# A change to a kernel

A Trainium2 kernel in Tile for eight cores. Each change is traced through the code before it is run; then its result is given, and at the end why.

## The inputs

From the reference program:

~~~python
kernel_name = 'mk_sandwich_d1_jaxref_r8_d74506'
~~~

The reference program's inputs, by name, type and shape, before any split over the cores:

~~~text
L0_attn_x: bfloat16 [16, 256, 128]
L0_attn_w_qkv: bfloat16 [384, 128]
L0_attn_b_qkv: bfloat16 [384]
L0_attn_w_o: bfloat16 [128, 128]
L0_attn_b_o: bfloat16 [128]
L0_ffn_Wqkv: bfloat16 [384, 128]
L0_ffn_bqkv: bfloat16 [384]
L0_ffn_Wo: bfloat16 [128, 128]
L0_ffn_bo: bfloat16 [128]
L0_ffn_g1: bfloat16 [128]
L0_ffn_be1: bfloat16 [128]
L0_ffn_g2: bfloat16 [128]
L0_ffn_be2: bfloat16 [128]
L0_ffn_Wg: bfloat16 [8, 128]
L0_ffn_W1: bfloat16 [8, 128, 512]
L0_ffn_b1: bfloat16 [8, 512]
L0_ffn_W2: bfloat16 [8, 512, 128]
L0_ffn_b2: bfloat16 [8, 128]
~~~

## The kernel

This version passes the check below. Parts that the changes do not touch are left out, as marked.

~~~python
from contextlib import ExitStack
import ml_dtypes
import numpy as np
import concourse.bass as bass
import concourse.tile as tile
from concourse import mybir
from concourse.kernels.custom_comms.mesh import tile_mesh_allgather_device, tile_mesh_alltoall_device
F32 = mybir.dt.float32
BF16 = mybir.dt.bfloat16
F16 = mybir.dt.float16
ALU = mybir.AluOpType
AF = mybir.ActivationFunctionType
AX = mybir.AxisListType
EPS = 1e-5
GROUPS = [list(range(8))]
LN_EXP_SET = 6
LEAD = 5
CAP = 64
def input_shard_spec():
    return {"L0_attn_x": (("core_a", "core_b", "hbm"), None, None)}
def _consts():
    p = np.arange(128)
    eye = np.eye(128)
    pos = p % 8
    bf = np.zeros((128, 7, 128), np.float32)
    bf[:, 0] = eye
    bf[:, 1] = eye - 1.0 / 128
    bf[:, 2] = p[:, None] < p[None, :]
    bf[:, 3] = 1.0
    for r in range(8):
        bf[r, 4] = pos == r
        bf[r, 5] = -30000.0 * (pos != r)
    blk = np.zeros((128, 8, 64), np.float32)
    for r in range(8):
        blk[r, r] = 1.0
    for e in range(2):
        bf[e, 6, 64 * e : 64 * e + 64] = 1.0
    base = np.zeros((128, 2, 8), np.float32)
    base[0] = float(CAP) * np.arange(8)
    bf = np.concatenate([bf.reshape(128, -1), blk.reshape(128, -1), base.reshape(128, -1)], 1)
    f32 = np.zeros((128, 128 + 4 + 4 + 16 + 16), np.float32)
    f32[:, 0:128] = eye - 1.0 / 128
# ... lines 43 to 45 left out
    f32[:, 136:152] = np.tile(float(CAP) * np.arange(8), 2)[None, :]
    f32[:, 152:168] = np.tile(8.0 - np.arange(8), 2)[None, :]
    h = np.zeros((128, 512 + 256), np.float16)
    h[:, :512] = np.arange(512)[None, :]
    h[:, 512:640] = eye
    h[:, 640:768] = 1.0
    return bf.astype(ml_dtypes.bfloat16), f32, h
def kernel(tc: tile.TileContext, ins: dict, outs: list) -> None:
    nc = tc.nc
# ... lines 55 to 57 left out
    cb_d = nc.inline_tensor(cb_np, name="cb")
    cf_d = nc.inline_tensor(cf_np, name="cf")
    ch_d = nc.inline_tensor(ch_np, name="ch")
    V, A, G, T = nc.vector, nc.scalar, nc.gpsimd, nc.tensor
    with (
        tc.tile_pool(name="const", bufs=1) as cp,
        tc.tile_pool(name="work", bufs=1) as wk,
        tc.tile_pool(name="rot", bufs=3) as rot,
        tc.tile_pool(name="psa", bufs=2, space=bass.MemoryType.PSUM) as psa,
        tc.tile_pool(name="psp", bufs=1, space=bass.MemoryType.PSUM) as psp,
        ExitStack() as st1,
    ):
# ... lines 70 to 75 left out
        psb = st1.enter_context(tc.tile_pool(name="psb", bufs=2, space=bass.MemoryType.PSUM))
        def acc(dt=F32, n=512):
            return psa.tile([128, n], dt, name="acc", tag="acc")
        def bank(which, dt=F32, n=512):
            return psp.tile([128, n], dt, name=which, tag=which)
        def wt(shape, dt, name):
            return wk.tile(shape, dt, name=name)
        x0 = wt([128, 4, 128], BF16, "x0")
        nc.sync.dma_start(out=x0[:].rearrange("p b d -> p (b d)"), in_=x[:, :, :].rearrange("s (n b) d -> (s n) (b d)", b=4))
        cb = cp.tile([128, cb_np.shape[1]], BF16, name="cb")
        nc.scalar.dma_start(out=cb[:, 0:256], in_=cb_d[:, 0:256])
        ident, cen, tri, ones_b, mskl, mskr = (cb[:, 128 * k : 128 * k + 128] for k in range(6))
        blk = cb[:, 896 : 896 + 512]
        base16 = cb[:, 1408:1424]
        blkT = cb[:, 768:896]
        wq1 = cp.tile([128, 3, 128], BF16, name="wq1")
        nc.scalar.dma_start(out=wq1[:], in_=ins["L0_attn_w_qkv"][:, :].rearrange("(t p) d -> p t d", p=128))
        brow = cp.tile([12, 128], BF16, name="brow")
        nc.sync.dma_start(out=brow[0:3, :], in_=ins["L0_attn_b_qkv"][:].rearrange("(t p) -> t p", p=128))
        cf = cp.tile([128, cf_np.shape[1]], F32, name="cf")
        G.dma_start(out=cf[:, 128:], in_=cf_d[:, 128:])
        wo1 = cp.tile([128, 128], BF16, name="wo1")
        nc.scalar.dma_start(out=wo1[:], in_=ins["L0_attn_w_o"][:, :])
        nc.sync.dma_start(out=brow[3:6, :], in_=ins["L0_ffn_bqkv"][:].rearrange("(t p) -> t p", p=128))
        wq2 = cp.tile([128, 3, 128], BF16, name="wq2")
        G.dma_start(out=wq2[:], in_=ins["L0_ffn_Wqkv"][:, :].rearrange("(t p) d -> p t d", p=128))
        wo2 = cp.tile([128, 128], BF16, name="wo2")
        G.dma_start(out=wo2[:], in_=ins["L0_ffn_Wo"][:, :])
        wg = cp.tile([8, 128], BF16, name="wg")
        G.dma_start(out=wg[:], in_=ins["L0_ffn_Wg"][:, :])
        G.dma_start(out=cf[:, 0:128], in_=cf_d[:, 0:128])
# ... lines 107 to 109 left out
        gb = cp.tile([128, 4, 128], BF16, name="gb")
        for k, nm in enumerate(("L0_ffn_g1", "L0_ffn_be1", "L0_ffn_g2", "L0_ffn_be2")):
            nc.sync.dma_start(out=gb[:, k, :], in_=ins[nm][:].partition_broadcast(128))
        ch = cp.tile([128, ch_np.shape[1]], F16, name="ch")
        nc.sync.dma_start(out=ch[:], in_=ch_d[:, :])
        iota, ident16, ones16 = ch[:, 0:512], ch[:, 512:640], ch[:, 640:768]
        b1p = cp.tile([128, 4, 128], BF16, name="b1p")
        G.memset(b1p[:], 0.0)
        nc.sync.dma_start(out=b1p[0:8, :, :], in_=ins["L0_ffn_b1"][:, :].rearrange("(k e) (c f) -> (e c) k f", e=2, c=4))
        b2p = cp.tile([128, 4, 128], BF16, name="b2p")
        G.memset(b2p[:], 0.0)
        nc.sync.dma_start(out=b2p[0:2, :, :], in_=ins["L0_ffn_b2"][:, :].rearrange("(k e) d -> e k d", e=2))
        w1 = cp.tile([128, 8, 512], BF16, name="w1")
        nc.sync.dma_start(out=w1[:], in_=ins["L0_ffn_W1"][:, :, :].rearrange("e d f -> d e f"))
        w2 = cp.tile([128, 32, 128], BF16, name="w2")
        nc.sync.dma_start(out=w2[:], in_=ins["L0_ffn_W2"][:, :, :].rearrange("e (c p) d -> p (e c) d", p=128))
        epsc = cp.tile([128, 1], F32, name="epsc")
        V.memset(epsc[:], EPS)
        def moments(src, n, name):
            st = wt([128, n, 6], F32, name + "_st")
            mv = wt([128, n, 2], F32, name + "_mv")
            for b in range(n):
                V.bn_stats(out=st[:, b, :], in_=src[:, b, :])
            for b in range(n):
                V.bn_aggr(out=mv[:, b, :], in_=st[:, b, :])
            return mv
        def rstd(mv, n, name, between=None):
            ln = wt([128, n], F32, name + "_ln")
            rs = wt([128, n], F32, name + "_rs")
            A.activation(out=ln[:], in_=mv[:, :, 1], func=AF.Ln, bias=epsc[:])
            if between:
                between()
            A.activation(out=rs[:], in_=ln[:], func=AF.Exp, scale=-0.5)
            return rs
        def stats(src, n, name):
            mv = moments(src, n, name)
            return mv, rstd(mv, n, name)
        def norm(eng, dst, src, mv, rs, b):
            eng.tensor_scalar(
                out=dst, in0=src, scalar1=mv[:, b, 0:1], scalar2=rs[:, b : b + 1], op0=ALU.subtract, op1=ALU.mult
            )
        turn = iter(range(100))
        def crit(dt=F32, n=512):
            return bank("po%d" % (next(turn) % 2), dt, n)
        a32 = wt([128, 4, 128], F32, "a32")
        a16 = wt([128, 4, 128], BF16, "a16")
        alo = wt([128, 2, 128], BF16, "alo")
        def cpt(shape, dt, name):
            return cp.tile(shape, dt, name=name)
# ... lines 159 to 221 left out
        kT = wt([128, 512], BF16, "kT")
        qb = wt([128, 512], BF16, "qb")
        q4 = wt([128, 4, 512], BF16, "q4")
        vA = wt([128, 4, 16, 9], BF16, "vA")
# ... lines 226 to 228 left out
        wq1T = cp.tile([128, 3, 128], BF16, name="wq1T")
        bc1 = cp.tile([128, 3], F32, name="bc1")
        pieces = prep()
        pqk = {}
        def masked_q(cs):
            for k in range(4):
                V.tensor_scalar(out=q4[:, k, cs], in0=qb[:, cs], scalar1=cf[:, 128 + k : 129 + k], scalar2=None, op0=ALU.mult)
        def qk(s, pq, pk):
            cs = slice(256 * s, 256 * s + 256)
            T.matmul(pq[:, 0:256], lhsT=wq1T[:, 0, :], rhs=aT[:, cs], start=True, stop=True)
            T.matmul(pk[:, 0:256], lhsT=wq1T[:, 1, :], rhs=aT[:, cs], start=True, stop=True)
            A.activation(out=kT[:, cs], in_=pk[:, 0:256], func=AF.Identity, bias=bc1[:, 1:2])
            V.tensor_scalar(out=qb[:, cs], in0=pq[:, 0:256], scalar1=bc1[:, 0:1], scalar2=None, op0=ALU.add)
        def values(s):
            pv = acc()
            for m in range(2):
                t = 2 * s + m
                T.matmul(pv[:, 128 * m : 128 * m + 128], lhsT=aT[:, 128 * t : 128 * t + 128], rhs=wq1T[:, 2, :], start=True, stop=True)
            V.tensor_copy(out=vA[:, 2 * s : 2 * s + 2, :, 0:8], in_=pv[:, 0:256].rearrange("p (t h c) -> p t h c", t=2, h=16))
        def setup():
# ... lines 249 to 266 left out
            big = [psb.tile([128, 1024], F32, name="pqk", tag="big") for _ in range(2)]
            qk(0, big[0], big[1])
            masked_q(slice(0, 128))
            qk(1, crit(), crit())
            values(0)
            scores(0)
            scores(1)
            next(pieces)
            masked_q(slice(256, 384))
            values(1)
            return mv, rs
        SC1 = float(1.0 / np.sqrt(np.float32(128)))
        SC2 = float(1.0 / np.sqrt(32.0))
        sct = {}
        steps = [(s, ip, m) for s in range(2) for ip in range(2) for m in range(2)]
        def scores(n):
            g, (s, ip, m) = n // 8, steps[n % 8]
            sc = sct[n] = psb.tile([128, 1024], F32, name="sc", tag="big")
            for i2 in range(2):
                i = 2 * ip + i2
                T.matmul(
                    sc[:, 512 * i2 : 512 * i2 + 512].rearrange("p (j l) -> p j l", j=4),
                    lhsT=kT[32 * i : 32 * i + 32, 256 * s + 128 * m : 256 * s + 128 * m + 128],
                    rhs=q4[32 * i : 32 * i + 32, :, 256 * s + 128 * g : 256 * s + 128 * g + 128],
                    start=True, stop=True, tile_position=(32 * i, 0),
                )
        hTs, pos = {}, {}
        def heads(g, s):
            po = pos.pop((g, s))
            pov = po[:, 0:144].rearrange("p (h c) -> p h c", h=16)
            rc = wt([128, 16], F32, "rc%d%d" % (g, s))
            V.reciprocal(out=rc[:], in_=pov[:, :, 8])
            hd = wt([128, 16, 8], BF16, "hd%d%d" % (g, s))
            V.tensor_tensor(out=hd[:], in0=pov[:, :, 0:8], in1=rc[:].unsqueeze(2).to_broadcast([128, 16, 8]), op=ALU.mult)
            return hd
        def turn_heads(g, s, hd):
            pt = acc(BF16, 1024)
            T.transpose(pt[:, 0:128], hd[:].rearrange("p h c -> p (h c)"), ident)
            V.tensor_copy(
                out=hTs[g][:].rearrange("p (b s n) -> p s b n", b=2, s=2)[:, s],
                in_=pt[:, 0:128].rearrange("p (b n) -> p b n", b=2),
            )
        def step(n):
            g, (s, ip, m) = n // 8, steps[n % 8]
            if n % 8 == 0:
                hTs[g] = wt([128, 256], BF16, "hT%d" % g)
            if (ip, m) == (0, 0):
                pos[g, s] = bank("po%d" % s)
            e = rot.tile([128, 8, 128], BF16, name="ex", tag="ex")
            A.activation(out=e[:].rearrange("p j l -> p (j l)"), in_=sct.pop(n)[:], func=AF.Exp, scale=SC1)
            if n + 2 < 16:
                scores(n + 2)
            pov = pos[g, s][:, 0:144].rearrange("p (h c) -> p h c", h=16)
            for ij in range(8):
                h = 8 * ip + ij
                T.matmul(
                    pov[:, h, :], lhsT=e[:, ij, :], rhs=vA[:, 2 * s + m, h, :],
                    start=(ip == 0 and m == 0 and ij == 0), stop=(m == 1), skip_group_check=True,
                )
        prs, x1ss, lns = {}, {}, {}
        def residual(part):
            if part == 0:
                prs[1] = bank("po0")
            kw = dict(start=part == 0, stop=False, skip_group_check=True)
            prv = prs[1][:, 0:256].rearrange("p (b d) -> p b d", b=2)
            if part == 0:
                T.matmul(prv, lhsT=ident, rhs=a16[:, 2:4, :], **kw)
            elif part == 1:
                T.matmul(prv, lhsT=ident, rhs=alo[:], **kw)
            else:
                T.matmul(prv, lhsT=ones_b, rhs=bo1p[:].unsqueeze(1).to_broadcast([128, 2, 128]), **kw)
        def project(g):
            if g == 0:
                prs[0] = acc()
            prv = prs[g][:, 0:256].rearrange("p (b d) -> p b d", b=2)
            for b in range(2):
                T.matmul(
                    prv[:, b, :], lhsT=hTs[g][:, 128 * b : 128 * b + 128], rhs=wo1T[:],
                    start=(g == 0), stop=True, skip_group_check=True,
                )
            if g == 0:
                r1 = wt([128, 2, 128], F32, "r1")
                V.tensor_tensor(out=r1[:], in0=prv, in1=a32[:, 0:2, :], op=ALU.add)
                prv = r1
            prs[g] = prv
            lns[g] = moments(prv, 2, "ln1%d" % g)
        def finish1(g, rs):
            x1s = x1ss[g] = wt([128, 2, 128], F32, "x1s%d" % g)
            for b in range(2):
                V.scalar_tensor_tensor(
                    out=x1s[:, b, :], in0=prs[g][:, b, :], scalar=rs[:, b : b + 1], in1=x0[:, 2 * g + b, :], op0=ALU.mult, op1=ALU.add
                )
        def exchange(g, x1s):
            x1 = wt([128, 2, 128], F32, "x1%d" % g)
            tile_mesh_alltoall_device(
                tc, x1[:].rearrange("p b d -> p (b d)"), x1s[:].rearrange("p b d -> p (b d)"),
                pattern="R (s a S) f -> S (R s a) f", sizes={"S": 8, "R": 8, "s": 2, "a": 8}, replica_groups=GROUPS,
            )
            return x1
        g1b, be1b, g2b, be2b = (gb[:, k, :] for k in range(4))
        q2s, v2s = [], []
        for g in range(2):
            q2 = wt([128, 4, 256], BF16, "q2%d" % g)
            G.memset(q2[:], 0.0)
            v2 = wt([128, 2, 4, 33], BF16, "v2%d" % g)
            G.memset(v2[:, :, :, 32:33], 1.0)
            q2s.append(q2)
            v2s.append(v2)
        def gather(g, fin):
            al = wt([128, 8, 256], BF16, "al%d" % g)
            tile_mesh_allgather_device(tc, al[:], fin[:].rearrange("p b d -> p (b d)"), "R p f -> S p R f", replica_groups=GROUPS)
            ov = out[:, :, :].rearrange("s (a R g b) d -> g (s a) R (b d)", R=8, a=8, g=2)[g]
            for k in range(2):
                (nc.sync, nc.gpsimd if g == 0 else nc.scalar)[k].dma_start(out=ov[:, 4 * k : 4 * k + 4], in_=al[:, 4 * k : 4 * k + 4, :])
        def layer2(g, x1s_all):
            N = lambda nm: "%s%d" % (nm, g)
            def bk(tag, dt=F32, n=512):
                if g == 1:
                    return psc[0].tile([128, n], dt, name="cc", tag="cc")
                return acc(dt, n) if tag == "acc" else bank(tag, dt, n)
            ev = V.tensor_copy if g == 0 else A.copy
            x1 = x1s_all[g]
            mv = moments(x1, 2, N("ln2"))
            yield
            rs = rstd(mv, 2, N("ln2"))
            yield
            c16 = wt([128, 2, 128], BF16, N("c16"))
            c32 = wt([128, 2, 128], F32, N("c32"))
            clo = wt([128, 2, 128], BF16, N("clo"))
            for b in range(2):
                norm(V, c16[:, b, :], x1[:, b, :], mv, rs, b)
            for b in range(2):
                norm(G, c32[:, b, :], x1[:, b, :], mv, rs, b)
                G.tensor_tensor(out=clo[:, b, :], in0=c32[:, b, :], in1=c16[:, b, :], op=ALU.subtract)
            pt = bk("acc", BF16, 1024)
            for b in range(2):
                T.transpose(pt[:, 128 * b : 128 * b + 128], c16[:, b, :], ident)
            yield
            cT = wt([128, 256], BF16, N("cT"))
            ev(out=cT[:], in_=pt[:, 0:256])
            yield
            pq = bk("acc")
            T.matmul(pq[:, 0:256], lhsT=wq2T[:, 0, :], rhs=cT[:], start=True, stop=True)
            pk = bk("acc")
            T.matmul(pk[:, 0:256], lhsT=wq2T[:, 1, :], rhs=cT[:], start=True, stop=True)
            yield
            q2, v2 = q2s[g], v2s[g]
            k2 = wt([128, 256], BF16, N("k2"))
            if g == 1:
                A.activation(out=k2[:], in_=pk[:, 0:256], func=AF.Identity, bias=bc[:, 4:5])
            else:
                V.tensor_scalar(out=k2[:], in0=pk[:, 0:256], scalar1=bc[:, 4:5], scalar2=None, op0=ALU.add)
            for h in range(4):
                ps = slice(32 * h, 32 * h + 32)
                if h == 3:
                    A.activation(out=q2[ps, h, :], in_=pq[ps, 0:256], func=AF.Identity, bias=bc[ps, 3:4])
                else:
                    V.tensor_scalar(out=q2[ps, h, :], in0=pq[ps, 0:256], scalar1=bc[ps, 3:4], scalar2=None, op0=ALU.add)
            yield
            pv = bk("acc")
            for b in range(2):
                T.matmul(pv[:, 128 * b : 128 * b + 128], lhsT=cT[:, 128 * b : 128 * b + 128], rhs=wq2T[:, 2, :], start=True, stop=True)
            ev(out=v2[:, :, :, 0:32], in_=pv[:, 0:256].rearrange("p (t h c) -> p t h c", t=2, h=4))
            yield
            po = bk("po1")
            pov = po[:, 0:264].rearrange("p (b h c) -> p b h c", b=2, h=4)
            h2 = wt([128, 2, 128], BF16, N("h2"))
            scs = []
            for b in range(2):
                sc = bk("acc")
                scs.append(sc)
                scv = sc[:].rearrange("p (h q) -> p h q", h=4)
                T.matmul(scv, lhsT=mskl, rhs=mskr.unsqueeze(1).to_broadcast([128, 4, 128]), start=True, stop=False)
                T.matmul(scv, lhsT=k2[:, 128 * b : 128 * b + 128], rhs=q2[:, :, 128 * b : 128 * b + 128], start=False, stop=True)
            yield
            for b in range(2):
                e = rot.tile([128, 4, 128], BF16, name="e2", tag="e2")
                A.activation(out=e[:].rearrange("p h q -> p (h q)"), in_=scs[b][:], func=AF.Exp, scale=SC2)
                for h in range(4):
                    T.matmul(
                        pov[:, b, h, :], lhsT=e[:, h, :], rhs=v2[:, b, h, :],
                        start=(b == 0 and h == 0), stop=True, skip_group_check=True,
                    )
            yield
            rc = wt([128, 2, 4], F32, N("rc2"))
            V.reciprocal(out=rc[:], in_=pov[:, :, :, 32])
            V.tensor_tensor(
                out=h2[:].rearrange("p b (h c) -> p b h c", h=4), in0=pov[:, :, :, 0:32],
                in1=rc[:].unsqueeze(3).to_broadcast([128, 2, 4, 32]), op=ALU.mult,
            )
            pt = bk("acc", BF16, 1024)
            for b in range(2):
                T.transpose(pt[:, 128 * b : 128 * b + 128], clo[:, b, :], ident)
            cTl = wt([128, 256], BF16, N("cTl"))
            ev(out=cTl[:], in_=pt[:, 0:256])
            yield
            pr = bk("po0")
            prv = pr[:, 0:256].rearrange("p (b d) -> p b d", b=2)
            for b in range(2):
                T.matmul(prv[:, b, :], lhsT=ident, rhs=c16[:, b, :], start=(b == 0), stop=False, skip_group_check=True)
                T.matmul(prv[:, b, :], lhsT=ident, rhs=clo[:, b, :], start=False, stop=False, skip_group_check=True)
                T.matmul(prv[:, b, :], lhsT=ones_b, rhs=bo2p[:], start=False, stop=False, skip_group_check=True)
            h2T = wt([128, 2, 128], BF16, N("h2T"))
            pt = bk("acc", BF16, 1024)
            for b in range(2):
                T.transpose(pt[:, 128 * b : 128 * b + 128], h2[:, b, :], ident)
            ev(out=h2T[:].rearrange("p b d -> p (b d)"), in_=pt[:, 0:256])
            yield
            for b in range(2):
                T.matmul(prv[:, b, :], lhsT=h2T[:, b, :], rhs=wo2T[:], start=False, stop=True, skip_group_check=True)
            pg = bk("po1")
            pgv = pg[:, 0:16].rearrange("p (b e) -> p b e", b=2)
            for b in range(2):
                bs = slice(128 * b, 128 * b + 128)
                kw = dict(skip_group_check=True)
                T.matmul(pgv[:, b, :], lhsT=cT[:, bs], rhs=gch[:], start=(b == 0), stop=False, **kw)
                T.matmul(pgv[:, b, :], lhsT=cT[:, bs], rhs=gcl[:], start=False, stop=False, **kw)
                T.matmul(pgv[:, b, :], lhsT=cTl[:, bs], rhs=gch[:], start=False, stop=False, **kw)
# ... lines 485 to 493 left out
            for b in range(2):
                V.scalar_tensor_tensor(out=u[:, b, :], in0=prv[:, b, :], scalar=mv[:, b, 0:1], in1=g1b, op0=ALU.subtract, op1=ALU.mult)
            yield
            lg = wt([128, 2, 8], F32, N("lg"))
            mx = wt([128, 2], F32, N("mx"))
            mi = wt([128, 2], F32, N("mi"))
            oh = wt([128, 2, 8], BF16, N("oh"))
            sl = wt([128, 2, 8], F32, N("sl"))
            slot = wt([128, 2], F32, N("slot"))
            rank8 = cf[:, 152:168].rearrange("p (b e) -> p b e", b=2)
            bc8 = lambda t: t[:].unsqueeze(2).to_broadcast([128, 2, 8])
            for b in range(2):
                V.scalar_tensor_tensor(out=lg[:, b, :], in0=pgv[:, b, :], scalar=rs[:, b : b + 1], in1=lc[:], op0=ALU.mult, op1=ALU.add)
            V.tensor_reduce(out=mx[:], in_=lg[:], axis=AX.X, op=ALU.max)
            for b in range(2):
                V.scalar_tensor_tensor(out=lg[:, b, :], in0=lg[:, b, :], scalar=mx[:, b : b + 1], in1=rank8[:, b, :], op0=ALU.is_ge, op1=ALU.mult)
            yield
            V.tensor_reduce(out=mi[:], in_=lg[:], axis=AX.X, op=ALU.max)
            V.tensor_tensor(out=oh[:], in0=rank8, in1=bc8(mi), op=ALU.is_equal)
            for b in range(2):
                V.scalar_tensor_tensor(out=y16[:, b, :], in0=u[:, b, :], scalar=rs[:, b : b + 1], in1=be1b, op0=ALU.mult, op1=ALU.add)
            yield
            pp = bk("po1")
            ppv = pp[:, 0:16].rearrange("p (b e) -> p b e", b=2)
            T.matmul(pp[:, 0:16], lhsT=ones_b, rhs=base16, start=True, stop=False, skip_group_check=True)
            T.matmul(pp[:, 0:16], lhsT=tri, rhs=oh[:].rearrange("p b e -> p (b e)"), start=False, stop=False, skip_group_check=True)
            T.matmul(ppv[:, 1, :], lhsT=ones_b, rhs=oh[:, 0, :], start=False, stop=True, skip_group_check=True)
            yield
            V.tensor_tensor(out=sl[:], in0=ppv, in1=oh[:], op=ALU.mult)
            V.tensor_reduce(out=slot[:], in_=sl[:], axis=AX.X, op=ALU.add)
            D = wt([128, 2, 512], BF16, N("D"))
            dg = wt([128, 2, 128], F16, N("dg"))
            for b in range(2):
                V.tensor_scalar(out=D[:, b, :], in0=iota, scalar1=slot[:, b : b + 1], scalar2=None, op0=ALU.is_equal)
            for b in range(2):
                G.tensor_scalar(out=dg[:, b, :], in0=ident16, scalar1=slot[:, b : b + 1], scalar2=None, op0=ALU.mult)
            yield
            pd = bk("acc")
            for b in range(2):
                T.matmul(pd[:], lhsT=y16[:, b, :], rhs=D[:, b, :], start=(b == 0), stop=(b == 1))
            yield
            xd = wt([128, 512], BF16, N("xd"))
            A.copy(out=xd[:, 0:256], in_=pd[:, 0:256])
            V.tensor_copy(out=xd[:, 256:512], in_=pd[:, 256:512])
            ps = bk("po1")
            T.matmul(ps[:, 0:256], lhsT=ones16, rhs=dg[:].rearrange("p b t -> p (b t)"), start=True, stop=True)
            yield
            slb = wt([128, 256], F16, N("slb"))
            A.copy(out=slb[:], in_=ps[:, 0:256])
            DT = wt([128, 4, 256], BF16, N("DT"))
            for k in range(4):
                V.tensor_scalar(out=DT[:, k, :], in0=slb[:], scalar1=cf[:, 132 + k : 133 + k], scalar2=None, op0=ALU.is_equal)
            osb = wt([128, 4, 128], BF16, N("osb"))
            pm = bk("po0")
            pmv = pm[:, 0:256].rearrange("p (b d) -> p b d", b=2)
            for b in range(2):
                T.matmul(pmv[:, b, :], lhsT=ident, rhs=y16[:, b, :], start=(b == 0), stop=False, skip_group_check=True)
            hes = {}
            def up(k):
                ph = bk("acc")
                T.matmul(ph[:], lhsT=b1p[:, k, :], rhs=blk, start=True, stop=False, skip_group_check=True)
                for e2 in range(2):
                    e = 2 * k + e2
                    for c in range(4):
                        o = 256 * e2 + 64 * c
                        T.matmul(
                            ph[:, o : o + 64], lhsT=w1[:, e, 128 * c : 128 * c + 128], rhs=xd[:, 64 * e : 64 * e + 64],
                            start=False, stop=(e2 == 1 and c == 3), skip_group_check=True,
                        )
                he = hes[k] = rot.tile([128, 2, 4, 64], BF16, name="he", tag="he")
                hev = he[:].rearrange("p e c t -> p (e c t)")
                A.activation(out=hev, in_=ph[:], func=AF.Relu)
            def down(k):
                po = bk("po1")
                T.matmul(po[:, 0:128], lhsT=blkT, rhs=b2p[:, k, :], start=True, stop=False, skip_group_check=True)
                for c in range(4):
                    for e2 in range(2):
                        T.matmul(
                            po[64 * e2 : 64 * e2 + 64, 0:128], lhsT=hes[k][:, e2, c, :], rhs=w2[:, 4 * (2 * k + e2) + c, :],
                            start=False, stop=(c == 3), tile_position=(0, 64 * e2), skip_group_check=True,
                        )
                (V.tensor_copy if k % 2 else A.copy)(out=osb[:, k, :], in_=po[:, 0:128])
            def combine(k):
                for b in range(2):
                    T.matmul(
                        pmv[:, b, :], lhsT=DT[:, k, 128 * b : 128 * b + 128], rhs=osb[:, k, :],
                        start=False, stop=(k == 3), skip_group_check=True,
                    )
            yield
            up(0)
            up(1)
            yield
            for k in range(4):
                down(k)
                if k + 2 < 4:
                    up(k + 2)
                yield
                if k:
                    combine(k - 1)
            combine(3)
            yield
            z = wt([128, 2, 128], F32, N("z"))
            mv = moments(pmv, 2, N("ln4"))
            yield
            rs = rstd(mv, 2, N("ln4"))
            z4 = wt([128, 2, 128], F32, N("z4"))
            for b in range(2):
                V.scalar_tensor_tensor(out=z[:, b, :], in0=pmv[:, b, :], scalar=mv[:, b, 0:1], in1=g2b, op0=ALU.subtract, op1=ALU.mult)
            yield
            for b in range(2):
                V.scalar_tensor_tensor(out=z4[:, b, :], in0=z[:, b, :], scalar=rs[:, b : b + 1], in1=be2b, op0=ALU.mult, op1=ALU.add)
            mv = moments(z4, 2, N("ln5"))
            yield
            rs = rstd(mv, 2, N("ln5"))
            for b in range(2):
                V.tensor_scalar(out=z4[:, b, :], in0=z4[:, b, :], scalar1=mv[:, b, 0:1], scalar2=None, op0=ALU.subtract)
            yield
            fin = wt([128, 2, 128], BF16, N("fin"))
            for b in range(2):
                V.scalar_tensor_tensor(out=fin[:, b, :], in0=z4[:, b, :], scalar=rs[:, b : b + 1], in1=x1[:, b, :], op0=ALU.mult, op1=ALU.add)
            gather(g, fin)
        x1 = [None, None]
        psc = []
        gens = [layer2(0, x1), layer2(1, x1)]
        ET = mybir.EngineType
        with tc.manual_schedule(engines={ET.PE, ET.Activation, ET.DVE}):
            mv, rs = setup()
            hd = {}
            posts = {
                4: lambda: turn_heads(0, 0, hd[0]),
                8: lambda: turn_heads(0, 1, hd[1]),
                9: lambda: project(0),
                12: lambda: turn_heads(1, 0, hd[2]),
            }
            for n in range(16):
# ... lines 629 to 632 left out
                if n % 4 == 3:
                    hd[n // 4] = heads(n // 8, n // 4 % 2)
                if n < 2:
                    masked_q(slice(256 * n + 128, 256 * n + 256))
                if n < 3:
                    next(pieces, None)
                if n == 0:
                    for b in range(4):
# ... lines 641 to 649 left out
                elif n == 14:
                    residual(0)
                    residual(1)
                    next(pieces, None)
                elif n == 15:
                    residual(2)
                    next(pieces, None)
            next(gens[0])
            turn_heads(1, 1, hd[3])
            next(gens[0])
            project(1)
            next(gens[0])
            rs1 = rstd(lns[1], 2, "ln11")
            next(gens[0])
            finish1(1, rs1)
            x1[1] = exchange(1, x1ss[1])
            for _ in pieces:
                pass
            st1.close()
            psc.append(st1.enter_context(tc.tile_pool(name="psc", bufs=4, space=bass.MemoryType.PSUM)))
            for _ in range(LEAD - 4):
                next(gens[0], None)
            while gens:
                for t in list(gens):
                    try:
                        next(t)
                    except StopIteration:
                        gens.remove(t)
~~~

## The check

Each version is built for the chip and then run in the instruction-level simulator with its race detector on. The run must end, and the outputs must be finite and agree with the reference within bounds. A version can fail by a data race, a semaphore race, a deadlock, NaN or inf, wrong values, a read of memory that it has not written, or a refusal by the build. The simulator fills memory that was never written with NaN and refuses most reads of bytes that still belong to an earlier tile. Tile gives a tile its slot at its first write; tiles of one tag take their slots in the order in which the code first writes them, while other ready work may be reordered; a deadlock over slots is found when the kernel is built.

## Change 1, to the kernel above

~~~diff
--- before.py
+++ after.py
@@ -15,6 +15,7 @@
 GROUPS = [list(range(8))]
 LN_EXP_SET = 6
 LEAD = 5
+BIG = 1e30
 CAP = 64
 def input_shard_spec():
     return {"L0_attn_x": (("core_a", "core_b", "hbm"), None, None)}
@@ -29,7 +30,7 @@
     bf[:, 3] = 1.0
     for r in range(8):
         bf[r, 4] = pos == r
-        bf[r, 5] = -30000.0 * (pos != r)
+        bf[r, 5] = -1e30 * (pos != r)
     blk = np.zeros((128, 8, 64), np.float32)
     for r in range(8):
         blk[r, r] = 1.0
@@ -291,13 +292,14 @@
                     start=True, stop=True, tile_position=(32 * i, 0),
                 )
         hTs, pos = {}, {}
+        rc1, rc2, cm = wt([128, 64], F32, "rc1"), wt([128, 16], F32, "rc2"), wt([128, 2], F32, "cm")
         def heads(g, s):
             po = pos.pop((g, s))
             pov = po[:, 0:144].rearrange("p (h c) -> p h c", h=16)
-            rc = wt([128, 16], F32, "rc%d%d" % (g, s))
-            V.reciprocal(out=rc[:], in_=pov[:, :, 8])
+            rc = rc1[:, 32 * g + 16 * s : 32 * g + 16 * s + 16]
+            V.reciprocal(out=rc, in_=pov[:, :, 8])
             hd = wt([128, 16, 8], BF16, "hd%d%d" % (g, s))
-            V.tensor_tensor(out=hd[:], in0=pov[:, :, 0:8], in1=rc[:].unsqueeze(2).to_broadcast([128, 16, 8]), op=ALU.mult)
+            V.tensor_tensor(out=hd[:], in0=pov[:, :, 0:8], in1=rc.unsqueeze(2).to_broadcast([128, 16, 8]), op=ALU.mult)
             return hd
         def turn_heads(g, s, hd):
             pt = acc(BF16, 1024)
@@ -372,13 +374,56 @@
             G.memset(v2[:, :, :, 32:33], 1.0)
             q2s.append(q2)
             v2s.append(v2)
+        als = {}
         def gather(g, fin):
-            al = wt([128, 8, 256], BF16, "al%d" % g)
-            tile_mesh_allgather_device(tc, al[:], fin[:].rearrange("p b d -> p (b d)"), "R p f -> S p R f", replica_groups=GROUPS)
+            n = 256 + 4 * g
+            al = als[g] = wt([128, 8, n], BF16, "al%d" % g)
+            tile_mesh_allgather_device(tc, al[:], fin[:], "R p f -> S p R f", replica_groups=GROUPS)
             ov = out[:, :, :].rearrange("s (a R g b) d -> g (s a) R (b d)", R=8, a=8, g=2)[g]
             for k in range(2):
-                (nc.sync, nc.gpsimd if g == 0 else nc.scalar)[k].dma_start(out=ov[:, 4 * k : 4 * k + 4], in_=al[:, 4 * k : 4 * k + 4, :])
-        def layer2(g, x1s_all):
+                (nc.sync, nc.gpsimd if g == 0 else nc.scalar)[k].dma_start(out=ov[:, 4 * k : 4 * k + 4], in_=al[:, 4 * k : 4 * k + 4, 0:256])
+        ft = wt([128, 8], F32, "ft")
+        def verdict(dst):
+            for k, (t, op) in enumerate(((rc1, ALU.max), (rc1, ALU.min), (rc2, ALU.max), (rc2, ALU.min))):
+                V.tensor_reduce(out=ft[:, k : k + 1], in_=t[:], axis=AX.X, op=op)
+            tot = ft[:, 4:5]
+            V.tensor_scalar(out=tot, in0=cm[:, 0:1], scalar1=CAP + 0.5, scalar2=None, op0=ALU.is_le)
+            for src, lim, op in (
+                (cm[:, 1:2], CAP + 0.5, ALU.is_le), (ft[:, 0:1], BIG, ALU.is_le), (ft[:, 2:3], BIG, ALU.is_le),
+                (ft[:, 1:2], 1.0 / BIG, ALU.is_ge), (ft[:, 3:4], 1.0 / BIG, ALU.is_ge),
+            ):
+                V.scalar_tensor_tensor(out=tot, in0=src, scalar=float(lim), in1=tot, op0=op, op1=ALU.add)
+            V.tensor_scalar(out=dst, in0=tot.to_broadcast([128, 4]), scalar1=5.5, scalar2=None, op0=ALU.is_lt)
+        def softmax_rows(sc, scale):
+            n = sc.shape[1] // 128
+            mx = rot.tile([128, 1], F32, name="smx", tag="smx")
+            V.tensor_reduce(out=mx[:], in_=sc, axis=AX.X, op=ALU.max)
+            V.tensor_scalar(out=mx[:], in0=mx[:], scalar1=-scale, scalar2=None, op0=ALU.mult)
+            e = rot.tile([128, 256], BF16, name="sme", tag="sme")
+            A.activation(out=e[:, 0 : 128 * n], in_=sc, func=AF.Exp, scale=scale, bias=mx[:])
+            pt = acc(BF16, 1024)
+            for k in range(n):
+                T.transpose(pt[:, 128 * k : 128 * k + 128], e[:, 128 * k : 128 * k + 128], ident)
+            eT = rot.tile([128, 2, 128], BF16, name="smT", tag="smT")
+            V.tensor_copy(out=eT[:, 0:n, :], in_=pt[:, 0 : 128 * n].rearrange("p (n q) -> p n q", n=n))
+            return eT
+        def safe_attention1(g, s):
+            po = pos[g, s] = bank("po%d" % s)
+            pov = po[:, 0:144].rearrange("p (h c) -> p h c", h=16)
+            for h in range(16):
+                r = slice(32 * (h // 4), 32 * (h // 4) + 32)
+                sc = psc[0].tile([128, 512], F32, name="cc", tag="cc")
+                T.matmul(
+                    sc[:, 0:256], lhsT=q4[r, h % 4, 256 * s + 128 * g : 256 * s + 128 * g + 128], rhs=kT[r, 256 * s : 256 * s + 256],
+                    start=True, stop=True, tile_position=(32 * (h // 4), 0),
+                )
+                eT = softmax_rows(sc[:, 0:256], SC1)
+                for m in range(2):
+                    T.matmul(
+                        pov[:, h, :], lhsT=eT[:, m, :], rhs=vA[:, 2 * s + m, h, :],
+                        start=(h == 0 and m == 0), stop=(m == 1), skip_group_check=True,
+                    )
+        def layer2(g, x1s_all, safe=False):
             N = lambda nm: "%s%d" % (nm, g)
             def bk(tag, dt=F32, n=512):
                 if g == 1:
@@ -431,15 +476,27 @@
             po = bk("po1")
             pov = po[:, 0:264].rearrange("p (b h c) -> p b h c", b=2, h=4)
             h2 = wt([128, 2, 128], BF16, N("h2"))
+            if safe:
+                for b in range(2):
+                    bs = slice(128 * b, 128 * b + 128)
+                    for h in range(4):
+                        sc = bk("acc")
+                        T.matmul(sc[:, 0:128], lhsT=mskr, rhs=mskl, start=True, stop=False)
+                        T.matmul(sc[:, 0:128], lhsT=q2[:, h, bs], rhs=k2[:, bs], start=False, stop=True)
+                        eT = softmax_rows(sc[:, 0:128], SC2)
+                        T.matmul(
+                            pov[:, b, h, :], lhsT=eT[:, 0, :], rhs=v2[:, b, h, :],
+                            start=(b == 0 and h == 0), stop=True, skip_group_check=True,
+                        )
             scs = []
-            for b in range(2):
+            for b in range(0 if safe else 2):
                 sc = bk("acc")
                 scs.append(sc)
                 scv = sc[:].rearrange("p (h q) -> p h q", h=4)
                 T.matmul(scv, lhsT=mskl, rhs=mskr.unsqueeze(1).to_broadcast([128, 4, 128]), start=True, stop=False)
                 T.matmul(scv, lhsT=k2[:, 128 * b : 128 * b + 128], rhs=q2[:, :, 128 * b : 128 * b + 128], start=False, stop=True)
             yield
-            for b in range(2):
+            for b in range(0 if safe else 2):
                 e = rot.tile([128, 4, 128], BF16, name="e2", tag="e2")
                 A.activation(out=e[:].rearrange("p h q -> p (h q)"), in_=scs[b][:], func=AF.Exp, scale=SC2)
                 for h in range(4):
@@ -448,11 +505,11 @@
                         start=(b == 0 and h == 0), stop=True, skip_group_check=True,
                     )
             yield
-            rc = wt([128, 2, 4], F32, N("rc2"))
-            V.reciprocal(out=rc[:], in_=pov[:, :, :, 32])
+            rc = rc2[:, 8 * g : 8 * g + 8].rearrange("p (b h) -> p b h", b=2)
+            V.reciprocal(out=rc, in_=pov[:, :, :, 32])
             V.tensor_tensor(
                 out=h2[:].rearrange("p b (h c) -> p b h c", h=4), in0=pov[:, :, :, 0:32],
-                in1=rc[:].unsqueeze(3).to_broadcast([128, 2, 4, 32]), op=ALU.mult,
+                in1=rc.unsqueeze(3).to_broadcast([128, 2, 4, 32]), op=ALU.mult,
             )
             pt = bk("acc", BF16, 1024)
             for b in range(2):
@@ -518,81 +575,102 @@
             T.matmul(pp[:, 0:16], lhsT=ones_b, rhs=base16, start=True, stop=False, skip_group_check=True)
             T.matmul(pp[:, 0:16], lhsT=tri, rhs=oh[:].rearrange("p b e -> p (b e)"), start=False, stop=False, skip_group_check=True)
             T.matmul(ppv[:, 1, :], lhsT=ones_b, rhs=oh[:, 0, :], start=False, stop=True, skip_group_check=True)
+            for b in range(2):
+                T.matmul(pp[:, 16:24], lhsT=ones_b, rhs=oh[:, b, :], start=False, stop=(b == 1), skip_group_check=True)
+            if safe:
+                T.matmul(pp[:, 32:48], lhsT=tri, rhs=oh[:].rearrange("p b e -> p (b e)"), start=False, stop=False, skip_group_check=True)
+                T.matmul(pp[:, 40:48], lhsT=ones_b, rhs=oh[:, 0, :], start=False, stop=True, skip_group_check=True)
+                place = wt([128, 2], F32, N("place"))
+                V.tensor_tensor(out=sl[:], in0=pp[:, 32:48].rearrange("p (b e) -> p b e", b=2), in1=oh[:], op=ALU.mult)
+                V.tensor_reduce(out=place[:], in_=sl[:], axis=AX.X, op=ALU.add)
             yield
             V.tensor_tensor(out=sl[:], in0=ppv, in1=oh[:], op=ALU.mult)
             V.tensor_reduce(out=slot[:], in_=sl[:], axis=AX.X, op=ALU.add)
-            D = wt([128, 2, 512], BF16, N("D"))
-            dg = wt([128, 2, 128], F16, N("dg"))
-            for b in range(2):
-                V.tensor_scalar(out=D[:, b, :], in0=iota, scalar1=slot[:, b : b + 1], scalar2=None, op0=ALU.is_equal)
-            for b in range(2):
-                G.tensor_scalar(out=dg[:, b, :], in0=ident16, scalar1=slot[:, b : b + 1], scalar2=None, op0=ALU.mult)
-            yield
-            pd = bk("acc")
-            for b in range(2):
-                T.matmul(pd[:], lhsT=y16[:, b, :], rhs=D[:, b, :], start=(b == 0), stop=(b == 1))
-            yield
-            xd = wt([128, 512], BF16, N("xd"))
-            A.copy(out=xd[:, 0:256], in_=pd[:, 0:256])
-            V.tensor_copy(out=xd[:, 256:512], in_=pd[:, 256:512])
-            ps = bk("po1")
-            T.matmul(ps[:, 0:256], lhsT=ones16, rhs=dg[:].rearrange("p b t -> p (b t)"), start=True, stop=True)
-            yield
-            slb = wt([128, 256], F16, N("slb"))
-            A.copy(out=slb[:], in_=ps[:, 0:256])
-            DT = wt([128, 4, 256], BF16, N("DT"))
-            for k in range(4):
-                V.tensor_scalar(out=DT[:, k, :], in0=slb[:], scalar1=cf[:, 132 + k : 133 + k], scalar2=None, op0=ALU.is_equal)
-            osb = wt([128, 4, 128], BF16, N("osb"))
-            pm = bk("po0")
-            pmv = pm[:, 0:256].rearrange("p (b d) -> p b d", b=2)
-            for b in range(2):
-                T.matmul(pmv[:, b, :], lhsT=ident, rhs=y16[:, b, :], start=(b == 0), stop=False, skip_group_check=True)
-            hes = {}
-            def up(k):
-                ph = bk("acc")
-                T.matmul(ph[:], lhsT=b1p[:, k, :], rhs=blk, start=True, stop=False, skip_group_check=True)
-                for e2 in range(2):
-                    e = 2 * k + e2
+            if not safe:
+                V.tensor_reduce(out=cm[:, g : g + 1], in_=pp[:, 16:24], axis=AX.X, op=ALU.max)
+            for rnd in range(4 if safe else 1):
+                sr = slot
+                if safe:
+                    sr, ok = wt([128, 2], F32, N("sr")), wt([128, 2], F32, N("ok"))
+                    V.tensor_scalar(out=ok[:], in0=place[:], scalar1=float(CAP * rnd), scalar2=None, op0=ALU.is_ge)
+                    V.tensor_scalar(out=sr[:], in0=place[:], scalar1=float(CAP * rnd + CAP), scalar2=None, op0=ALU.is_lt)
+                    V.tensor_tensor(out=ok[:], in0=ok[:], in1=sr[:], op=ALU.mult)
+                    V.tensor_scalar(out=sr[:], in0=slot[:], scalar1=float(-CAP * rnd - 600), scalar2=None, op0=ALU.add)
+                    V.tensor_tensor(out=sr[:], in0=sr[:], in1=ok[:], op=ALU.mult)
+                    V.tensor_scalar(out=sr[:], in0=sr[:], scalar1=600.0, scalar2=None, op0=ALU.add)
+                D = wt([128, 2, 512], BF16, N("D"))
+                dg = wt([128, 2, 128], F16, N("dg"))
+                for b in range(2):
+                    V.tensor_scalar(out=D[:, b, :], in0=iota, scalar1=sr[:, b : b + 1], scalar2=None, op0=ALU.is_equal)
+                for b in range(2):
+                    G.tensor_scalar(out=dg[:, b, :], in0=ident16, scalar1=sr[:, b : b + 1], scalar2=None, op0=ALU.mult)
+                yield
+                pd = bk("acc")
+                for b in range(2):
+                    T.matmul(pd[:], lhsT=y16[:, b, :], rhs=D[:, b, :], start=(b == 0), stop=(b == 1))
+                yield
+                xd = wt([128, 512], BF16, N("xd"))
+                A.copy(out=xd[:, 0:256], in_=pd[:, 0:256])
+                V.tensor_copy(out=xd[:, 256:512], in_=pd[:, 256:512])
+                ps = bk("po1")
+                T.matmul(ps[:, 0:256], lhsT=ones16, rhs=dg[:].rearrange("p b t -> p (b t)"), start=True, stop=True)
+                yield
+                slb = wt([128, 256], F16, N("slb"))
+                A.copy(out=slb[:], in_=ps[:, 0:256])
+                DT = wt([128, 4, 256], BF16, N("DT"))
+                for k in range(4):
+                    V.tensor_scalar(out=DT[:, k, :], in0=slb[:], scalar1=cf[:, 132 + k : 133 + k], scalar2=None, op0=ALU.is_equal)
+                osb = wt([128, 4, 128], BF16, N("osb"))
+                if rnd == 0:
+                    pm = bk("po0")
+                    pmv = pm[:, 0:256].rearrange("p (b d) -> p b d", b=2)
+                    for b in range(2):
+                        T.matmul(pmv[:, b, :], lhsT=ident, rhs=y16[:, b, :], start=(b == 0), stop=False, skip_group_check=True)
+                hes = {}
+                def up(k):
+                    ph = bk("acc")
+                    T.matmul(ph[:], lhsT=b1p[:, k, :], rhs=blk, start=True, stop=False, skip_group_check=True)
+                    for e2 in range(2):
+                        e = 2 * k + e2
+                        for c in range(4):
+                            o = 256 * e2 + 64 * c
+                            T.matmul(
+                                ph[:, o : o + 64], lhsT=w1[:, e, 128 * c : 128 * c + 128], rhs=xd[:, 64 * e : 64 * e + 64],
+                                start=False, stop=(e2 == 1 and c == 3), skip_group_check=True,
+                            )
+                    he = hes[k] = rot.tile([128, 2, 4, 64], BF16, name="he", tag="he")
+                    hev = he[:].rearrange("p e c t -> p (e c t)")
+                    A.activation(out=hev, in_=ph[:], func=AF.Relu)
+                def down(k):
+                    po = bk("po1")
+                    T.matmul(po[:, 0:128], lhsT=blkT, rhs=b2p[:, k, :], start=True, stop=False, skip_group_check=True)
                     for c in range(4):
-                        o = 256 * e2 + 64 * c
+                        for e2 in range(2):
+                            T.matmul(
+                                po[64 * e2 : 64 * e2 + 64, 0:128], lhsT=hes[k][:, e2, c, :], rhs=w2[:, 4 * (2 * k + e2) + c, :],
+                                start=False, stop=(c == 3), tile_position=(0, 64 * e2), skip_group_check=True,
+                            )
+                    (V.tensor_copy if k % 2 else A.copy)(out=osb[:, k, :], in_=po[:, 0:128])
+                def combine(k):
+                    for b in range(2):
                         T.matmul(
-                            ph[:, o : o + 64], lhsT=w1[:, e, 128 * c : 128 * c + 128], rhs=xd[:, 64 * e : 64 * e + 64],
-                            start=False, stop=(e2 == 1 and c == 3), skip_group_check=True,
+                            pmv[:, b, :], lhsT=DT[:, k, 128 * b : 128 * b + 128], rhs=osb[:, k, :],
+                            start=False, stop=(k == 3), skip_group_check=True,
                         )
-                he = hes[k] = rot.tile([128, 2, 4, 64], BF16, name="he", tag="he")
-                hev = he[:].rearrange("p e c t -> p (e c t)")
-                A.activation(out=hev, in_=ph[:], func=AF.Relu)
-            def down(k):
-                po = bk("po1")
-                T.matmul(po[:, 0:128], lhsT=blkT, rhs=b2p[:, k, :], start=True, stop=False, skip_group_check=True)
-                for c in range(4):
-                    for e2 in range(2):
-                        T.matmul(
-                            po[64 * e2 : 64 * e2 + 64, 0:128], lhsT=hes[k][:, e2, c, :], rhs=w2[:, 4 * (2 * k + e2) + c, :],
-                            start=False, stop=(c == 3), tile_position=(0, 64 * e2), skip_group_check=True,
-                        )
-                (V.tensor_copy if k % 2 else A.copy)(out=osb[:, k, :], in_=po[:, 0:128])
-            def combine(k):
-                for b in range(2):
-                    T.matmul(
-                        pmv[:, b, :], lhsT=DT[:, k, 128 * b : 128 * b + 128], rhs=osb[:, k, :],
-                        start=False, stop=(k == 3), skip_group_check=True,
-                    )
-            yield
-            up(0)
-            up(1)
-            yield
-            for k in range(4):
-                down(k)
-                if k + 2 < 4:
-                    up(k + 2)
                 yield
-                if k:
-                    combine(k - 1)
-            combine(3)
-            yield
-            z = wt([128, 2, 128], F32, N("z"))
+                up(0)
+                up(1)
+                yield
+                for k in range(4):
+                    down(k)
+                    if k + 2 < 4:
+                        up(k + 2)
+                    yield
+                    if k:
+                        combine(k - 1)
+                combine(3)
+                yield
+                z = wt([128, 2, 128], F32, N("z"))
             mv = moments(pmv, 2, N("ln4"))
             yield
             rs = rstd(mv, 2, N("ln4"))
@@ -608,9 +686,13 @@
             for b in range(2):
                 V.tensor_scalar(out=z4[:, b, :], in0=z4[:, b, :], scalar1=mv[:, b, 0:1], scalar2=None, op0=ALU.subtract)
             yield
-            fin = wt([128, 2, 128], BF16, N("fin"))
-            for b in range(2):
-                V.scalar_tensor_tensor(out=fin[:, b, :], in0=z4[:, b, :], scalar=rs[:, b : b + 1], in1=x1[:, b, :], op0=ALU.mult, op1=ALU.add)
+            fin = wt([128, 256 + 4 * g], BF16, N("fin"))
+            if g == 1:
+                verdict(fin[:, 256:260])
+            for b in range(2):
+                V.scalar_tensor_tensor(
+                    out=fin[:, 128 * b : 128 * b + 128], in0=z4[:, b, :], scalar=rs[:, b : b + 1], in1=x1[:, b, :], op0=ALU.mult, op1=ALU.add
+                )
             gather(g, fin)
         x1 = [None, None]
         psc = []
@@ -675,3 +757,24 @@
                         next(t)
                     except StopIteration:
                         gens.remove(t)
+        fl, fi = wt([128, 1], BF16, "fl"), wt([1, 1], mybir.dt.int32, "fi")
+        V.tensor_reduce(out=fl[:], in_=als[1][:, :, 256], axis=AX.X, op=ALU.max)
+        pf = acc()
+        T.matmul(pf[0:1, 0:1], lhsT=fl[:], rhs=ones_b[:, 0:1], start=True, stop=True)
+        V.tensor_copy(out=fi[:], in_=pf[0:1, 0:1])
+        bad = nc.values_load(fi[0:1, 0:1], min_val=0, max_val=128)
+        with tc.If(bad > 0):
+            for g in range(2):
+                hTs[g] = wt([128, 256], BF16, "hT%d" % g)
+                for s in range(2):
+                    safe_attention1(g, s)
+                    turn_heads(g, s, heads(g, s))
+                if g == 1:
+                    for part in range(3):
+                        residual(part)
+                project(g)
+                finish1(g, rstd(lns[g], 2, "ln1%d" % g))
+                x1[g] = exchange(g, x1ss[g])
+            for g in range(2):
+                for _ in layer2(g, x1, safe=True):
+                    pass
~~~

### Trace

1. Hunks in order.
   - `BIG = 1e30` is added.
   - `bf[r, 5]` becomes -1e30.
   - `rc1` [128,64], `rc2` [128,16] and `cm` [128,2] are new F32 tiles in `wk`; `heads` writes slices of `rc1`.
   - `gather` takes `n = 256 + 4 * g` columns and keeps `als[g]`.
   - `ft`, `verdict`, `softmax_rows` (tags smx, sme, smT, acc) and `safe_attention1` (po0/po1, cc) are added.
   - `layer2` gets `safe`, slices of `rc2`, extra matmuls on `pp[:, 16:24]` and `pp[:, 32:48]`, and a loop `rnd`.
   - `fin` becomes [128, 256 + 4g].
   - The tail adds `fl`, `fi`, `pf`, `values_load` and `tc.If(bad > 0)` with a full recomputation.

2. Mask. Does -1e30 make NaN? `mskl` has row r equal to 1 where pos == r, and `mskr` row r holds -1e30 or -0. Their product has one nonzero `mskl` factor per key, so it is 0 or about -1e30, never inf times 0. Adding a score leaves about -1e30, and Exp of SC2 times that is 0. The diagonal-class keys stay unmasked, so each sum is positive. Both operands are finite in bf16, which closes it.

3. `rc1`. `heads` runs at n = 3, 7, 11, 15 with (g,s) = (0,0), (0,1), (1,0), (1,1), writing 0:16, 16:32, 32:48 and 48:64. All 64 columns are filled before `verdict` reads `t[:]`. `rc.unsqueeze(2)` gives [128,16,1], as the old form did.

4. `rc2` and `cm`. `rc2[:, 8g : 8g+8]` viewed as b=2, h=4 matches `pov[:, :, :, 32]`. `cm` column g is written under `if not safe`. Is the g=0 half written before `verdict` in generator 1? `gens[0]` has four explicit `next` calls and one more from `LEAD - 4` before the loop, and the two run the same number of yields, so generator 0 passes these lines earlier. Every byte read has a writer.

5. Yields of the fast path. With `safe=False` the loop has one trip, and the yields match the old ones: after `slot`/D, after `pd`, after `ps`, before `up`, after `up(1)`, four in the down loop, one after `combine(3)`. The interleaving and the order of acc, po and cc tiles are unchanged.

6. `pp[:, 16:24]` with `start=False`. Can it add onto stale data? The first matmul on `pp[:, 0:16]` has `start=True`. The Trainium skill's PSUM page states that this clears the written-bits of the whole 2 KiB bank on the written quadrants. That matmul writes all 128 partitions, so columns 16:24 are clear: b=0 overwrites and b=1 adds. The result is the per-expert count on every partition. The same clear covers 32:48, where the second matmul adds at 40:48 after `tri`. The maximum is read by DVE from PSUM as its sole tensor input.

7. `verdict`. Four reductions fill `ft[:, 0:4]` and `tot` is column 4. One test writes `tot` and five add to it, so 6 means good, and `is_lt 5.5` gives 0. Limits: counts at most 64.5, reciprocals between 1e-30 and 1e30, all representable in fp32. `tot.to_broadcast([128, 4])` is a step-0 read and writes `fin[:, 256:260]`. All operands are SBUF starting at partition 0, so the two-input quadrant hazard does not arise. The in-place update of one element reads and writes the same place.

8. `fin` and `gather`. For g=1, columns 0:256 come from two `scalar_tensor_tensor` writes and 256:260 from `verdict`: 260 in all. `al` is [128,8,260], and the pattern "R p f -> S p R f" takes f = 260 from both sides. The output DMA takes `0:256`, so its shape [128,4,256] equals `ov`. For g=0 nothing changes in size. The helper's inner limits are not printed.

9. Flag. `als[1][:, :, 256]` is [128,8]; the max gives `fl` [128,1] in BF16, values 0 or 1. Is the bf16 output a low-precision accumulation? The operation is max, which selects an element and sums nothing. `pf[0:1,0:1]` is a 128-long sum between 0 and 128, matching `max_val=128`. The copy to int32 goes PSUM to SBUF on DVE, with a 4-byte result. All cores gather the same eight flags, so all take the same branch.

10. Does the branch run? The printed fast path shares 64 slots per expert, and an overflow would spill into the next expert's slots. If the drawn counts stay at 64 or less and the reciprocals within their limits, the flag is 0. The branch must be built either way, and be right if taken.

11. Slots inside the If. Could same-tag tiles deadlock? PSUM tags: psa 2, psp 2, psc 4 make 8 banks, `psb` being closed by `st1.close()`. In `safe_attention1` the order is cc `sc`, then acc `pt`, with `po` held in po0 or po1; `sc` frees after Exp and `pt` after the copy to `eT`. For g=1 `residual(0)` takes po0 after `heads(1, 0)` finished with it. In `layer2` safe with g=0, `sc` and `pt` alternate on two acc slots, each freed by an earlier instruction. With g=1, cc holds `po` plus rotating `sc`. No chain points forward.

12. Rounds. `pm` is made at `rnd == 0` and held over four rounds. At g=1 that is one cc slot, two for `ph`, one for `po`: four, as before; rounds 1 to 3 start with `pd` after the last `ph` is read. `combine` accumulates with `start=False`, and the written-bits survive `stop`, as the PSUM page says of last_mm. Round r maps a slot to slot - 64r if place lies in [64r, 64r+64), else 600, which no iota entry (0 to 511) equals. First trip: slot unchanged; last trip: minus 192. 4 x 64 covers 256 tokens.

13. `z` is created in each round and written only after the last; the three unwritten tiles take no slot, since a slot is given at the first write.

14. Safe attention indices. `scores` uses h = 8·ip + 4·i2 + j = 4i + j; `safe_attention1` uses row block h//4 and index h%4, which agrees. h=0 uses rows 0:32, h=15 rows 96:128 with `tile_position` 96. The transpose yields [key, query] as lhsT for `vA[:, 2s+m, h, :]`. Consistent.

15. Rewritten tiles: `hT`, `x1`, `al`, `fin` reuse one-slot tags; their first-pass readers precede them. `q2s` and `v2s` are not remade, so the zero blocks and ones stay. `alo`, `a16` and `x0` have distinct tags in the printed lines; parts of `prep` and `setup` are left out.

16. Collectives inside `tc.If`: the code of `exchange` and `gather` helpers is not printed, and the Trainium skill does not say how they behave under a branch. The branch decision is uniform, so no core waits for a peer that skipped it.

17. SBUF growth is about 3 KiB for the rot tags plus a few hundred bytes; no full sum can be formed.

18. Weighing. No step reached a failure. The riskiest new access is `pp[:, 16:24]` with no own start, closed by the bank-wide clear of the first `pp` matmul. The residual risk is the builder's handling of the large conditional with collectives. The forecast is a pass.

Verdict before the run: it passes the check (chance of passing: 64 in 100).

### Result

The version passed the check.

## Why change 1 passed

A near version read memory that it had not written, or went out of bounds:

~~~text
concourse.bass_interp.WorkerFailure: Worker process crashed during simulation: 1 (exit code 1), 2 (exit code 1), 3 (exit code 1), 4 (exit code 1), 5 (exit code 1)
Worker 1 raised RuntimeError: Attempt to read data for sbuf tensor fin1_1196 (id: 190) accessed memory that's partially uninitialized
(The other workers' errors are in this exception's `raised`, and on stderr.)
~~~

From that version to this one:

~~~diff
--- before.py
+++ after.py
@@ -394,5 +394,5 @@
             ):
                 V.scalar_tensor_tensor(out=tot, in0=src, scalar=float(lim), in1=tot, op0=op, op1=ALU.add)
-            V.tensor_scalar(out=dst, in0=tot, scalar1=5.5, scalar2=None, op0=ALU.is_lt)
+            V.tensor_scalar(out=dst, in0=tot.to_broadcast([128, 4]), scalar1=5.5, scalar2=None, op0=ALU.is_lt)
         def softmax_rows(sc, scale):
             n = sc.shape[1] // 128
@@ -689,5 +689,5 @@
             fin = wt([128, 256 + 4 * g], BF16, N("fin"))
             if g == 1:
-                verdict(fin[:, 256:257])
+                verdict(fin[:, 256:260])
             for b in range(2):
                 V.scalar_tensor_tensor(
~~~

The easiest place to break was the widened `fin` of group 1. It is allocated as `[128, 256 + 4 * g]`, so 260 columns, and `gather` hands all of them to the allgather through `fin[:]`. Columns 0 to 255 come from the two `scalar_tensor_tensor` writes. Columns 256 to 259 have one writer only: `verdict(fin[:, 256:260])`, whose last line broadcasts the single total with `tot.to_broadcast([128, 4])`.

The near version wrote `verdict(fin[:, 256:257])` from plain `tot`. Columns 257, 258 and 259 then had no writer, yet the collective still sent them. The message names `fin1_1196` as "partially uninitialized", which fits those three columns of group 1's tile. The message does not name the instruction, but the printed code reads `fin` only in `gather`, where the allgather takes it. The flag itself uses only column 256 (`als[1][:, :, 256]`), and the output DMA only `0:256`, so the other three are padding that must be written merely because it is sent.

The deciding rule comes from the message: every byte that the allgather sends must have been written.

The other risk, counts at `pp[:, 16:24]` with `start=False`, is held by the first `pp` matmul: per the Trainium skill's PSUM page, it clears the written-bits of the whole bank on the quadrants it writes.

On a chip. No chip run of this version is shown, and a pass in the simulator leaves that open.

The trace in hindsight. The forecast was right. Step 8 decided it: it counted 256 columns plus 256:260, "260 in all", and step 7 named the broadcast that fills the last four.

Step 17's estimate holds: smx is 4 bytes per partition, padded to 32, sme 512 and smT 512, so 1056 bytes, and `bufs=3` makes 3168, about 3 KiB. The 64 bytes more of `al1` and the small new tiles stay within "a few hundred bytes".

Steps 15 and 16 rested on left-out lines and unprinted helpers. The pass settles that the build accepts the conditional with its collectives. Whether the safe arm computes correct values is not run, if the flag was 0 as step 10 supposes.

To carry over. When a change widens a tile that a collective sends whole, count the written columns against the tile's width, padding included, and find the writer of each.
